# A change to a kernel

A Trainium2 kernel in Tile. Each change is traced through the code before it is run; then its result is given, and at the end why.

## The inputs

The reference program's inputs, by name, type and shape:

~~~text
x: float32 [4, 56, 56, 256]
L0_conv_wq: float32 [256, 256]
L0_conv_bq: float32 [256]
L0_conv_wk: float32 [256, 256]
L0_conv_bk: float32 [256]
L0_conv_wv: float32 [256, 256]
L0_conv_bv: float32 [256]
L0_conv_wo: float32 [256, 256]
L0_conv_bo: float32 [256]
L1_conv_global_feat: float32 [8, 256]
L1_conv_pos: float32 [8, 1024, 3]
L1_conv_W_adj: float32 [256, 256]
L1_conv_W_aff: float32 [256, 256]
L1_conv_b_aff: float32 [256]
L1_conv_ln_gamma: float32 [256]
L1_conv_ln_beta: float32 [256]
L2_conv_w_qkv: float32 [256, 768]
L2_conv_b_qkv: float32 [768]
L2_conv_w_proj: float32 [256, 256]
L2_conv_b_proj: float32 [256]
L2_conv_rpb0: float32 [4, 13, 13]
L2_conv_rpb1: float32 [4, 13, 13]
L3_conv_qkv_weight: float32 [768, 256]
L3_conv_qkv_bias: float32 [768]
L3_conv_proj_weight: float32 [256, 256]
L3_conv_proj_bias: float32 [256]
L3_conv_rel_bias_table: float32 [169, 8]
L3_conv_rel_index: int32 [2401]
~~~

## The kernel

This version passes the check below. Parts that the changes do not touch are left out, as marked.

~~~python
from contextlib import ExitStack
import numpy as np
import concourse.bass as bass
import concourse.tile as tile
from concourse import mybir
from concourse._compat import with_exitstack
from concourse.masks import make_identity
FP = mybir.dt.float32
I32 = mybir.dt.int32
AF = mybir.ActivationFunctionType
ALU = mybir.AluOpType
AX = mybir.AxisListType
# ... lines 13 to 15 left out
T = S * S
C = 256
P = 128
CC = C // P
# ... lines 20 to 22 left out
NCH = 7
CH = T // NCH
# ... lines 25 to 52 left out
    at = 0
# ... lines 54 to 68 left out
    out, at = {}, 0
# ... lines 70 to 78 left out
    out, at = {}, 0
# ... lines 80 to 99 left out
    for (a, b), (y0, (x0, x1), (r0, nr), (c0, n), nk, second, at) in types.items():
# ... lines 101 to 141 left out
def fused_blocks(ctx: ExitStack, tc: tile.TileContext, d: dict):
    nc = tc.nc
    out = d["out"]
    const = ctx.enter_context(tc.tile_pool(name="const", bufs=1))
# ... lines 146 to 173 left out
    bv0, bv2, bv3, baff, gamma, beta = (bc[:, i, :] for i in range(6))
# ... lines 175 to 197 left out
    with tc.tile_pool(name="setup", bufs=1) as sp:
        def toeplitz(dst, src, n, rows_q, first, mask):
# ... lines 200 to 205 left out
            for h in range(4):
# ... lines 207 to 211 left out
                step = 512 // n
                for k in range(0, nk, step):
# ... lines 214 to 217 left out
                    mv = mk.rearrange("p (k c) -> p k c", c=n)
                    mv = mv.to_broadcast([QT, kk, n]) if mv.shape[1] == 1 else mv[:, k:k + kk, :]
# ... lines 220 to 258 left out
    def group_stats(pool):
        st = pool.tile([P, CC, NCH, 6], FP, name="gn_st")
        mv = pool.tile([P, CC, 2], FP, name="gn_mv")
# ... lines 262 to 267 left out
        pm = ps_m()
# ... lines 269 to 278 left out
    def normalise(dst, src, gst, h):
        nc.vector.tensor_scalar(dst, src, gst[:, h, 0:1], gst[:, h, 1:2], ALU.subtract, ALU.mult)
    def project(w, col, rhs, n):
        pm = ps_m()
# ... lines 283 to 307 left out
            at = pool.tile([KP, 4 * QT], FP, tag="at", name="at", bufs=3)
# ... lines 309 to 338 left out
    def layer0():
        with tc.tile_pool(name="l0", bufs=1) as big, tc.tile_pool(name="l0w", bufs=2) as pool:
# ... lines 341 to 349 left out
                xn = pool.tile([P, CC, 8, PAD], FP, tag="xn", name="xn0")
# ... lines 351 to 371 left out
                xn = pool.tile([P, CC, 8 * PAD], FP, tag="xn", name="xnq0")
# ... lines 373 to 393 left out
    def layer1():
        with tc.tile_pool(name="l1", bufs=1) as big, tc.tile_pool(name="l1w", bufs=2) as pool:
# ... lines 396 to 398 left out
            for c in range(NCH):
                cols = slice(c * CH, (c + 1) * CH)
                x1 = pool.tile([P, CC, CH], FP, tag="x1", name="x1")
                sq = pool.tile([P, CC, CH], FP, tag="sq", name="sq", bufs=1)
# ... lines 403 to 421 left out
            for t in range(NT):
# ... lines 423 to 447 left out
                    at = pool.tile([QT, 4 * QT], FP, tag="at", name="at1", bufs=3)
# ... lines 449 to 465 left out
                mv = pool.tile([QT, 2], FP, tag="mv", name="mv1")
# ... lines 467 to 469 left out
                rstd = pool.tile([QT, 1], FP, tag="rstd", name="rstd")
                nc.gpsimd.tensor_tensor(rstd, mv[:, 1:2], mhalf[:QT, 0:1], ALU.pow)
                nc.vector.tensor_scalar(y, y, mv[:, 0:1], rstd, ALU.subtract, ALU.mult)
                nc.gpsimd.tensor_tensor(y, y, gamma[:QT], ALU.mult)
                nc.gpsimd.tensor_tensor(y, y, beta[:QT], ALU.add)
                nc.vector.scalar_tensor_tensor(y, y, 0.01, y, ALU.mult, ALU.max)
# ... lines 476 to 482 left out
    def layer2():
        with tc.tile_pool(name="l2", bufs=1) as big, tc.tile_pool(name="l2w", bufs=2) as pool:
# ... lines 485 to 494 left out
            for c in range(NCH):
                n = min(10, S - 8 * c)
                xn = pool.tile([P, CC, 10 * S], FP, tag="xn", name="xn2")
                for h in range(CC):
                    normalise(xn[:, h, :n * S], xT[:, h, 8 * c * S:(8 * c + n) * S], gst, h)
# ... lines 500 to 506 left out
                for t0 in range(0, len(tiles), 4):
                    pm = ps_m()
                    sizes = []
                    for j, (slot, r, nr) in enumerate(tiles[t0:t0 + 4]):
# ... lines 511 to 513 left out
                        sizes.append(nr * S)
# ... lines 515 to 522 left out
                for slot, r0, nr in sets:
                    xp = pool.tile([P, CC, 2, 2, 4 * G2], FP, tag="xp", name="xp2", bufs=1)
                    for h in range(CC):
                        for a in range(2):
                            src = xT[:, h, r0 * S:(r0 + 2 * nr) * S].rearrange("p (i a j b) -> p a b i j", a=2, b=2, j=G2)
                            normalise(xp[:, h, a, :, :nr * G2].rearrange("p b (i j) -> p b i j", j=G2), src[:, a], gst, h)
# ... lines 529 to 537 left out
            for g in range(NCH):
                xn = pool.tile([P, CC, 10 * S], FP, tag="xn", name="xnq2")
# ... lines 540 to 542 left out
                for h in range(CC):
                    normalise(xn[:, h, :CH], xT[:, h, g * CH:(g + 1) * CH], gst, h)
# ... lines 545 to 549 left out
                for i in range(4):
# ... lines 551 to 554 left out
                    elif t >= NT - 2:
# ... lines 556 to 561 left out
                    a, b = divmod(i, 2)
# ... lines 563 to 565 left out
                    elif g == NCH - 1:
# ... lines 567 to 573 left out
                    for head in range(0, 4, 2):
                        mk = m1 if nr1 == 8 else m1e[:, :, e1:e1 + 7, :]
                        attend(pool, 8 * S, head, (
# ... lines 577 to 579 left out
                            [(u * QT, n, lambda h, slot=slot, n=n: v1[:n, slot, h * HD:(h + 1) * HD])
                             for u, (slot, n) in enumerate(vt1)],
                        ), po, sums)
                    for head in range(4, 8, 2):
                        attend(pool, 8 * S, head, (
# ... lines 585 to 587 left out
                            [(u * QT, n, lambda h, slot=slot, n=n: v2[:n, a, b, slot, (h - 4) * HD:(h - 3) * HD])
                             for u, (slot, n) in enumerate(vt2)],
# ... lines 590 to 598 left out
    def layer3(store_rows):
        with tc.tile_pool(name="l3", bufs=1) as big, tc.tile_pool(name="l3w", bufs=2) as pool:
            gst = group_stats(big)
            for wr in range(8):
# ... lines 603 to 610 left out
                xn = pool.tile([P, CC, WC], FP, tag="xn", name="xn3")
                for h in range(CC):
                    for w, x in pieces(xn[:, h, :].rearrange("p (w i j) -> p w i j", i=7, j=7), h):
                        normalise(w, x, gst, h)
# ... lines 615 to 635 left out
                for head in range(0, NH, 2):
# ... lines 637 to 652 left out
                    nc.gpsimd.tensor_tensor(lg, lg, mx.to_broadcast([98, 2, 4, 98]), ALU.subtract)
# ... lines 654 to 660 left out
                        at = pool.tile([98, WC], FP, tag="at", name="at3", bufs=3)
# ... lines 662 to 676 left out
                for _, n, r0 in rows:
                    store_rows(r0, n)
    for b in range(NIMG):
# ... lines 680 to 685 left out
        layer1()
# ... lines 687 to 689 left out
def direct_blocks(ctx: ExitStack, tc: tile.TileContext, d: dict, watch):
    nc = tc.nc
    const = ctx.enter_context(tc.tile_pool(name="dconst", bufs=1))
    dram = ctx.enter_context(tc.tile_pool(name="ddram", bufs=1, space=bass.MemoryType.DRAM))
    ps = None
    no_step = lambda: None
    stream_of = [[d["x"][b] for b in range(NIMG)]]
    stream_of += [[dram.tile([C, T], FP, name=f"x{l}_{b}") for b in range(NIMG)] for l in range(1, 4)]
# ... lines 698 to 706 left out
    bv0, bv2, bv3, baff, gamma, beta = (bc[:, i, :] for i in range(6))
# ... lines 708 to 717 left out
    def psum_tile(tag, bufs, banks=1):
        shape = [P, 512] if banks == 1 else [P, banks, 512]
        return ps.tile(shape, FP, tag=tag, name="ps_" + tag, bufs=bufs)
# ... lines 721 to 727 left out
    parts_of = [NCH, NB0, NCH, 2 * NSB]
    raw = [[const.tile([P, CC, n, 6], FP, name=f"st{l}_{b}") for b in range(NIMG)] for l, n in enumerate(parts_of)]
    stats, pending = {}, []
    seen_parts = {}
    def add_stats(l, b, i, x):
        if l < 4:
# ... lines 734 to 736 left out
            if seen_parts[l, b] == parts_of[l]:
                pending.extend(group_stats(l, b))
    def group_stats(l, b):
        st = raw[l][b]
        mv = const.tile([P, CC, 2], FP, name=f"mv{l}_{b}")
        gst = const.tile([P, CC, 2], FP, name=f"gst{l}_{b}")
        dv = const.tile([P, CC], FP, name=f"dv{l}_{b}")
        def channels():
            for h in range(CC):
                nc.vector.bn_aggr(out=mv[:, h, :], in_=st[:, h].rearrange("p a b -> p (a b)"))
        def mean():
            pm = ps_m()
            nc.tensor.matmul(pm[:, :CC], lhsT=group, rhs=mv[:, :, 0], start=True, stop=True)
            nc.vector.tensor_copy(gst[:, :, 0], pm[:, :CC])
            nc.vector.tensor_tensor(dv, mv[:, :, 0], gst[:, :, 0], ALU.subtract)
            nc.vector.tensor_tensor(dv, dv, dv, ALU.mult)
            nc.vector.tensor_tensor(dv, dv, mv[:, :, 1], ALU.add)
# ... lines 754 to 762 left out
    def step_stats():
        if pending:
            pending.pop(0)()
    def known(l, b):
        while (l, b) not in stats:
            pending.pop(0)()
        return stats[l, b]
    def normalise(dst, src, gst, h):
        nc.vector.tensor_scalar(dst, src, gst[:, h, 0:1], gst[:, h, 1:2], ALU.subtract, ALU.mult)
    def project(w, col, rhs, n):
        pm = ps_m()
# ... lines 774 to 783 left out
        pm = ps_m()
# ... lines 785 to 793 left out
    def value_tiles(v, a, c, n, xn, w, bias, dst):
        t0, t1 = c * n // P, (c + 1) * n // P if (c + 1) * n < T else -(-T // P)
        pm = ps_m()
        sizes = [min(P, T - t * P) for t in range(t0, t1)]
        mine = sizes[2 * a:2 * a + 2]
        for j, k in enumerate(mine):
# ... lines 800 to 803 left out
        for k in sorted(set(mine)):
            js = [j for j, kj in enumerate(mine) if kj == k]
# ... lines 806 to 819 left out
    def attend_quads(pool, units):
        def logits(w):
# ... lines 822 to 824 left out
            for u, (k, q, *_) in enumerate(w["pieces"]):
# ... lines 826 to 833 left out
            nc.gpsimd.tensor_tensor(ev[1], ev[1], w["emask"].to_broadcast([nk, 2, nu * nq]), ALU.mult)
        def products(w):
            nk, nq = w["nk"], w["nq"]
            for k in range(2):
                for u, (_, _, v, start, stop) in enumerate(w["pieces"]):
# ... lines 839 to 843 left out
        held, done = None, no_step
        for w in units:
            logits(w)
            done()
            w["fill"]()
            if held:
                products(held)
                done = held["done"]
            held = w
        done()
        products(held)
        held["done"]()
    def attend_pairs(pool, units):
        def logits(w):
# ... lines 858 to 861 left out
            for i, (k, q, _) in enumerate(w["quads"]):
# ... lines 863 to 866 left out
            for a in range(2):
# ... lines 868 to 873 left out
                else:
                    nc.scalar.activation(ev, sv, AF.Exp)
                    nc.gpsimd.tensor_tensor(parts(ev), parts(ev), w["emask"], ALU.mult)
                w["e"].append(e)
# ... lines 878 to 884 left out
        def products(w):
            nk, nq = w["nk"], w["nq"]
            for k in range(2):
                for i, (_, _, v) in enumerate(w["quads"]):
# ... lines 889 to 895 left out
        held = None
        for w in units:
            logits(w)
            if held:
                both(held)
            w["fill"]()
            if held:
                products(held)
                held["done"]()
            held = w
        both(held)
        products(held)
        held["done"]()
    def spread(units, steps):
        n = len(units)
        for i, w in enumerate(units):
            mine = steps[i * len(steps) // n:(i + 1) * len(steps) // n]
            w["fill"] = lambda mine=mine: [f() for f in mine]
            yield w
    def lazily(make, i, n):
        made = []
        return [lambda k=k: (made or made.extend(make(i)), made[k]()) for k in range(n)]
    hr = lambda j: slice(j * HD, (j + 1) * HD)
    def layer0(early, big, pool, brief):
        types, width = tile_types()
        xs, looks = {}, {}
        def load(r, held=xs, tag="x"):
            b, g = divmod(r, NCH)
            held[r] = brief.tile([P, CC, CH], FP, tag=tag, name="x0", bufs=3 if tag == "x" else 4)
            nc.sync.dma_start(out=held[r], in_=tokens_of(0, b, g * CH, CH))
        def first_look(r):
            add_stats(0, *divmod(r, NCH), looks.pop(r))
        q = {(0, i): brief.tile([P, CC, BT], FP, tag="q", name="q0", bufs=6) for i in range(3)}
        for r in (3, 4, 5, 6, 0, 1, 2):
            load(r, *(() if r < 3 else (looks, "xs")))
# ... lines 931 to 934 left out
        known(0, 0)
# ... lines 936 to 947 left out
        def prepare(r):
            c = r % NCH
            xn = xns[r] = brief.tile([P, CC, CH + P // 2], FP, tag="xn", name="xn0")
            x = xs.pop(r)
            at = left(c, CH)
            for h in range(CC):
                normalise(xn[:, h, at:at + CH], x[:, h, :], known(0, r // NCH), h)
# ... lines 955 to 958 left out
            if 3 < r + 2 < NIMG * NCH:
                load(r + 2)
        def project_rows(r):
            b, g = divmod(r, NCH)
            xn = xns.pop(r)
            at = left(g, CH)
            v = brief.tile([P, 4, C], FP, tag="v", name="v0", bufs=1)
            def values(a):
                value_tiles(v, a, g, CH, xn, wv, bv0, vd[b])
# ... lines 968 to 974 left out
            def queries(m):
                pm = project(wq, m * P, lambda h: xn[:, h, at:at + CH], CH)
                y = 8 * g
                while y < 8 * (g + 1):
# ... lines 979 to 985 left out
            return [lambda f=f, m=m: f(m) for f in (values, keys, queries) for m in range(2)]
        def pair(r, t):
            b, g = divmod(r, NB0)
            ty = (tile_type(g, NB0), tile_type(t, NTC))
            (r0, _), (x0, x1) = key_range(TR * g, TR * (g + 1)), COLS[t:t + 2]
            _, _, (_, nr), _, nk, second, at = types[ty]
            c0, n = key_range(x0, x1)
            nq = TR * (x1 - x0)
            kk = (kE if t in (0, NTC - 1) else kI)[:, :, t // 2].rearrange("p q r c -> p q (r c)")
            qq = q[b, g].rearrange("p q (r c) -> p q r c", c=S)[:, :, :, x0:x1]
            box = {}
            def gather():
                box["o"] = psum_tile("o", 2)
                box["v"] = pool.tile([P, 2, C], FP, tag="vp", name="vp0", bufs=3)
                src = vd[b][:, :]
                for u, k0 in enumerate((0, second)):
                    for p, y, x, rows, cols in row_runs(k0, nk, n):
                        nc.sync.dma_start(out=box["v"][p:p + rows * cols, u, :], in_=bass.AP(
                            src.tensor, src.offset + ((r0 + y) * S + c0 + x) * C, [[S * C, rows], [C, cols], [1, C]]))
            def finish():
                pv = box["o"][:, :4 * nq].rearrange("p (q k c) -> p q k c", q=CC, c=nq)
                rs = pool.tile([P, CC * QT], FP, tag="rs", name="rs0")[:, :CC * nq]
                rv = rs.rearrange("p (q c) -> p q c", q=CC)
                if ty == (1, 1):
                    nc.vector.reciprocal(rv, pv[:, :, 1, :])
                else:
                    nc.vector.tensor_tensor(
                        rv, pv[:, :, 1, :],
                        outside[:, 3 * ty[0] + ty[1]:3 * ty[0] + ty[1] + 1, :nq].to_broadcast([P, CC, nq]), ALU.add)
                    nc.vector.reciprocal(rv, rv)
                seen_by_row(pool, rs, NTC * r + t)
                nc.vector.tensor_tensor(
                    attns[r].rearrange("p q (r c) -> p q r c", c=S)[:, :, :, x0:x1],
                    pv[:, :, 0, :].rearrange("p q (r c) -> p q r c", c=x1 - x0),
                    rs.rearrange("p (q r c) -> p q r c", q=CC, c=x1 - x0), ALU.mult)
            def quad(hq):
# ... lines 1022 to 1024 left out
                return (keys, lambda j: qq[hr(j), hq],
                        lambda j, u: box["v"][:nk, u, (4 * hq + j) * HD:(4 * hq + j + 1) * HD])
            m = [m0t[:nk, a:a + 1, at:at + 2 * nq].rearrange("p (o i) c -> p o i c", o=1).to_broadcast([nk, 2, 2, 2 * nq])
                 for a in range(2)]
            return dict(quads=[quad(0), quad(1)], nk=nk, nq=nq, mask=m[0], emask=m[1], first=gather, done=finish,
                        o=lambda k, i: box["o"][:, (2 * i + k) * nq:(2 * i + k + 1) * nq])
        def project_out(r):
            b, g = divmod(r, NB0)
            x = pool.tile([P, CC, BT], FP, tag="xr", name="xr0")
            nc.sync.dma_start(out=x, in_=tokens_of(0, b, g * BT, BT))
            def step(m):
                pm = project(wo, m * P, lambda h: attns[r][:, h, :], BT)
                nc.vector.scalar_tensor_tensor(x[:, m, :], pm, bo0[:, m:m + 1], x[:, m, :], ALU.add, ALU.add)
                if m:
                    add_stats(1, b, g, x)
                    nc.sync.dma_start(out=tokens_of(1, b, g * BT, BT), in_=x)
            return [lambda m=m: step(m) for m in range(CC)]
        def stream():
            n = NIMG * NCH
            rows = []
            for c in range(2, n):
                rows += lazily(project_rows, c, 6)
                rows.append(lambda c=c: prepare(c + 1) if c + 1 < n else None)
            look_at = {}
            for b in range(NIMG - 1):
                for i in range(NCH):
                    look_at.setdefault(NB0 * b + min(i // 2 + (b == 0), 3), []).append((b + 1) * NCH + i)
            gone = 0
            for r in range(NIMG * NB0):
                b, g = divmod(r, NB0)
                to = min(len(rows), (7 * (7 * r + 12)) // 8)
                steps, gone = rows[gone:to], to
                steps += [lambda i=i: first_look(i) for i in sorted(looks)]
                steps.append(lambda r=r: [load(i, looks, "xs") for i in look_at.get(r + 1, [])])
                for i in range(3 if g > 3 or g == 0 else 0):
                    steps.insert(2 * i, step_stats)
                if r:
                    steps += table[:3]
                    if len(table) in (1, 2, 3):
                        steps.append(tables.close)
                    del table[:3]
                    at = (len(steps) + 1) // 2
                    steps[at:at] = project_out(r - 1)
                attns[r] = pool.tile([P, CC, BT], FP, tag="attn", name="attn0")
                yield from spread([pair(r, t) for t in range(NTC)], steps)
        for r in range(3):
            prepare(r)
            if r == 0:
                load(3)
            if r < 2:
                for step in project_rows(r):
                    step()
# ... lines 1077 to 1081 left out
        for step in project_out(NIMG * NB0 - 1):
            step()
    def layer1(early, big, pool, late, next_layer):
        NB, REST = divmod(T, P)
        NC4 = NB // 4
        nonlocal m_bufs
        m_bufs = 1
        w_aff = weight(early, "waff", C)
        acc = big.tile([P, NB, C + 1], FP, name="acc")
        racc = big.tile([P, C + 1], FP, name="racc")
        xnT = big.tile([P, CC, (NB + 1) * P], FP, name="xnT")
        xw = big.tile([P, NB + 1, C + 1], FP, name="xw")
        xdr = big.tile([P, CC, P], FP, name="xdr")
        offd = big.tile([P, P], FP, name="offd")
        nc.vector.tensor_scalar(offd, ident, -1.0, 1.0, ALU.mult, ALU.add)
        nc.vector.memset(xw[:, :, C:], -1.0)
        def tokens(b, c, ps_a=ps_m):
            tiles = range(4 * c, min(4 * c + 4, NB + 1))
            k, m = P, len(tiles)
# ... lines 1101 to 1119 stand in the diff
                    for h in range(CC):
                        nc.tensor.matmul(pm[:k, i:i + 1], lhsT=sq[:, h, i * P:i * P + k], rhs=ones[:, 0:1],
                                         start=(h == 0), stop=(h == CC - 1))
                nc.vector.tensor_scalar_max(rn[:k, :m, 0], pm[:k, :m], TINY * TINY)
                nc.gpsimd.tensor_tensor(rn[:k, :m, 0], rn[:k, :m, 0], mhalf[:k, 0:1].to_broadcast([k, m]), ALU.pow)
                nc.gpsimd.tensor_tensor(
                    dg[:k, :m, :k], ident[:k, :k].rearrange("p (o q) -> p o q", o=1).to_broadcast([k, m, k]),
                    rn[:k, :m, :].to_broadcast([k, m, k]), ALU.mult)
            def values(i0):
                pm = ps_a()
                mm = min(2, m - i0)
                for i in range(i0, i0 + mm):
                    for h in range(CC):
                        nc.tensor.matmul(pm[:k, (i - i0) * C:(i - i0 + 1) * C], lhsT=box["x"][:, h, i * P:i * P + k],
                                         rhs=w_aff[:, h, :], start=(h == 0), stop=(h == CC - 1))
                evac(i0 // 2, xw[:k, 4 * c + i0:4 * c + i0 + mm, :C],
                     pm[:k, :mm * C].rearrange("p (a b) -> p a b", b=C))
            def unit_length():
                pm = ps_a()
                nc.tensor.matmul(pm[:, :n].rearrange("p (m k) -> p m k", k=k), lhsT=ones[:k, :], rhs=box["dg"][:k, :m, :k],
                                 start=True, stop=True)
                nc.vector.tensor_tensor(xnT[:, :, 4 * c * P:4 * c * P + n], box["x"][:, :, :n],
                                        pm[:, :n].rearrange("p (o k) -> p o k", o=1).to_broadcast([P, CC, n]), ALU.mult)
# ... lines 1143 to 1149 stand in the diff
            xd[j] = pool.tile([P, CC, P], FP, tag="xd", name="xd", bufs=3)
            for h in range(CC):
                nc.gpsimd.tensor_scalar_mul(xd[j][:, h, :], xnT[:, h, j * P:(j + 1) * P], adj[:, h:h + 1])
        def logits(b, j, first, last):
            n = (last - first) * P
            s = psum_tile("s", 2)
            for h in range(CC):
                nc.tensor.matmul(s[:, :n], lhsT=xd[j][:, h, :], rhs=xnT[:, h, first * P:last * P],
                                 start=(h == 0), stop=(h == CC - 1))
            e = pool.tile([P, 512], FP, tag="e", name="e1", bufs=3)
            nc.scalar.activation(e[:, :n], s[:, :n], AF.Exp, scale=5.0)
# ... lines 1161 to 1167 stand in the diff
            else:
                touched.add((b, i))
                copy(acc[:, i, :], pv[:, :C + 1])
        def rest_logits(q):
            s = psum_tile("s", 2)
# ... lines 1173 to 1181 left out
            for h in range(CC):
                nc.tensor.matmul(s[:REST, :REST], lhsT=xdr[:, h, :REST], rhs=xnT[:, h, NB * P:NB * P + REST],
                                 start=(h == 0), stop=(h == CC - 1))
            own = pool.tile([REST, REST], FP, tag="own", name="own", bufs=1)
            nc.scalar.activation(own, s[:REST, :REST], AF.Exp, scale=5.0)
            nc.gpsimd.tensor_tensor(own, own, offd[:REST, :REST], ALU.mult)
            return e, own
        def rest_transposed(e):
            at = pool.tile([P, 512], FP, tag="at", name="at1")
# ... lines 1191 to 1195 left out
        def rest_products(b, q, e, own, at):
            po = psum_tile("o", 2)
            for i in range(4):
                pv = [psum_tile("v", 2) for a in range(2)]
                for a in range(2):
                    half = slice(a * REST, (a + 1) * REST)
                    nc.tensor.matmul(pv[a][:, :C + 1], lhsT=e[half, i * P:(i + 1) * P], rhs=xw[half, NB, :], start=True, stop=True)
                for a in range(2):
                    add_up(b, 8 * q + 4 * a + i, pv[a], (nc.vector.tensor_copy, nc.scalar.copy)[a])
# ... lines 1205 to 1210 stand in the diff
                nc.vector.tensor_copy(racc, po[:, :C + 1])
            else:
                nc.vector.tensor_tensor(racc, racc, po[:, :C + 1], ALU.add)
        def transposed(b, j, first, last, e):
            at = pool.tile([P, 512], FP, tag="at", name="at1")
# ... lines 1216 to 1224 left out
        def products(b, j, first, last, e, at):
# ... lines 1226 to 1229 left out
            def by_row(i):
                nc.tensor.matmul(out[j][:, :C + 1], lhsT=e[:, col(i)] if i == j else at[:, col(i)],
                                 rhs=xw[:, i, :], start=(i == j), stop=(i == NB - 1))
# ... lines 1233 to 1236 left out
            rows = list(range(first, last))
            if first == j:
                by_row(rows.pop(0))
            for n, i in enumerate(others):
# ... lines 1241 to 1256 stand in the diff
            nc.gpsimd.tensor_tensor(u[:n], xw[:n, j, :C], baff[:n], ALU.add)
            if j < NB:
                nc.vector.tensor_tensor(y, out[j][:, :C + 1], acc[:, j, :], ALU.add)
            else:
                nc.vector.tensor_copy(y[:n], racc[n:])
                nc.vector.tensor_tensor(y[:n], y[:n], racc[:n], ALU.add)
            nc.vector.reciprocal(rd[:n], y[:n, C:])
            y = y[:n, :C]
            nc.vector.scalar_tensor_tensor(y, y, rd[:n], u[:n], ALU.mult, ALU.add)
            st = pool.tile([P, 6], FP, tag="st", name="st1")
            mv = pool.tile([P, 2], FP, tag="mv", name="mv1")
            nc.vector.bn_stats(out=st[:n], in_=y)
            nc.vector.bn_aggr(out=mv[:n], in_=st[:n])
# ... lines 1270 to 1279 stand in the diff
                    nc.tensor.transpose(pt[:, h * n:(h + 1) * n], y[:, h * P:(h + 1) * P], ident[:n, :n])
                pt = pt[:, :CC * n].rearrange("p (h q) -> p h q", h=CC)
                t0 = j * P
                while t0 < j * P + n:
                    c = t0 // CH
                    t1 = min(j * P + n, (c + 1) * CH)
                    x = residual(b, c)
                    xv = x[:, :, t0 - c * CH:t1 - c * CH]
                    nc.vector.tensor_tensor(xv, xv, pt[:, :, t0 - j * P:t1 - j * P], ALU.add)
                    full[b, c] = full.get((b, c), 0) + t1 - t0
                    if full[b, c] == CH:
# ... lines 1291 to 1296 stand in the diff
            if b == 0:
                units += [(b, None, q) for q in range(2)]
            for j in range(NB):
                units += [(b, j, i, min(i + 4, NB)) for i in range(j, NB, 4)]
                if j == 0:
                    units.append((b, None, 2))
                if b + 1 < NIMG and 0 <= j - 20 < 2:
                    units.append((b + 1, None, j - 20))
# ... lines 1305 to 1333 stand in the diff
                for c in (NC4, 2 * w[2], 2 * w[2] + 1):
                    now((w[0], c))
                return rest_logits(w[2])
            now((w[0], (w[3] - 1) // 4))
            return logits(*w)
        e = begin(units[0])
        for k, w in enumerate(units):
            b, j, first = w[:3]
            if first == j:
# ... lines 1343 to 1346 left out
                if (b, j) == (NIMG - 2, 8):
                    small += [(done + 20, step, None) for step in next_layer()]
# ... lines 1349 to 1354 left out
            if j is None:
                rest_products(b, first, *e, at)
                done += 4
                if first == NC4 // 2 - 1:
                    last_add = finish(b, NB)
            else:
# ... lines 1361 to 1369 stand in the diff
        xs = held["xs"] = {}
        def load(i):
            b, c = divmod(i, 2 * NSB)
            xs[i] = early.tile([P, CC, WC2], FP, tag="x", name="x2")
            nc.sync.dma_start(out=xs[i], in_=tokens_of(2, b, c * WC2, WC2))
        held["load"] = load
        load(0)
        held["w"] = weight(early, "wqkv2", 3 * C)
        bias = held["bias"] = early.tile([P, 4, w1 + w2], FP, name="bias2", bufs=1)
        for a in (1, 0):
            nc.sync.dma_start(out=bias[:, 2 * a:2 * a + 2, :], in_=d["bias2"][:, 2 * a:2 * a + 2, :])
        def exponential(h, i):
            part = bias[:, h, i * (w1 + w2) // 3:(i + 1) * (w1 + w2) // 3]
            nc.scalar.activation(part, part, AF.Exp)
        return [lambda h=h, i=i: exponential(h, i) for h in (2, 3) for i in range(3)]
    def layer2(held, big, pool, brief, last_steps):
        nonlocal m_bufs
        m_bufs = 2
        xs, load, w_qkv, bias = (held[n] for n in ("xs", "load", "w", "bias"))
# ... lines 1389 to 1396 left out
        def prepare(i):
            b, c = divmod(i, 2 * NSB)
            x = xs.pop(i)
            if i + 1 < NIMG * 2 * NSB:
                load(i + 1)
            xn = xns[i] = brief.tile([P, CC, 448], FP, tag="xn", name="xn2")
            at = left(c, WC2)
            for h in range(CC):
                normalise(xn[:, h, at:at + WC2], x[:, h, :], known(2, b), h)
# ... lines 1406 to 1409 left out
        def project_rows(i):
            b, c = divmod(i, 2 * NSB)
            xn = xns.pop(i)
# ... lines 1413 to 1417 left out
            def values(a):
                value_tiles(v, a, c, WC2, xn, w_qkv[:, :, 2 * C:], bv2, vd[b])
# ... lines 1420 to 1439 left out
            return [lambda f=f, m=m: f(m) for f in (values, keys, queries) for m in range(2)]
        def pair(r, m, i):
            im, g = divmod(r, NSB)
            box = {}
# ... lines 1444 to 1451 left out
            else:
                n, y, at0 = G2, g, w1
                a, b = divmod(i, 2)
# ... lines 1455 to 1457 left out
            _, ways, (_, nr), nc_, nk, second, at = (types2 if m else types1)[tile_type(y, n // TR), 0 if m else i % 2]
# ... lines 1459 to 1463 left out
            def gather():
                box["o"] = psum_tile("o", 2)
                box["v"] = pool.tile([P, 2, 2, P], FP, tag="vp", name="vp2", bufs=3)
                src = vd[im][:, :]
                for t in range(2):
# ... lines 1469 to 1473 left out
                    for u, k0 in enumerate((0, second)):
                        for p, ky, kx, rows, some in row_runs(k0, nk, nc_):
                            nc.sync.dma_start(out=box["v"][p:p + rows * some, t, u, :], in_=bass.AP(
                                src.tensor, src.offset + v0 + ky * sr + kx * sc, [[sr, rows], [sc, some], [1, P]]))
            def finish():
                pv = box["o"][:, :4 * nq].rearrange("p (t k c) -> p t k c", t=2, c=nq)
                rs = pool.tile([P, 2 * QT], FP, tag="rs", name="rs2")[:, :2 * nq]
                nc.vector.reciprocal(rs.rearrange("p (t c) -> p t c", t=2), pv[:, :, 1, :])
                seen_by_row(pool, rs, NIMG * NB0 * NTC + 8 * r + 4 * m + i)
                dst = view(attns[r])
                if cols[0][1] == cols[1][0]:
                    nc.vector.tensor_tensor(
                        dst[:, :, cols[0][0]:cols[1][1]].rearrange("p r (t c) -> p t r c", t=2),
                        pv[:, :, 0, :].rearrange("p t (r c) -> p t r c", c=nw),
                        rs.rearrange("p (t r c) -> p t r c", t=2, c=nw), ALU.mult)
                else:
                    for t, (x0, x1) in enumerate(cols):
                        nc.vector.tensor_tensor(dst[:, :, x0:x1], pv[:, t, 0, :].rearrange("p (r c) -> p r c", c=nw),
                                                rs[:, t * nq:(t + 1) * nq].rearrange("p (r c) -> p r c", c=nw), ALU.mult)
            def quad(t):
# ... lines 1494 to 1496 left out
                return keys, lambda j: qq[hr(j), :, cols[t][0]:cols[t][1]], lambda j, u: box["v"][:nk, t, u, hr(j)]
# ... lines 1498 to 1500 left out
            return dict(quads=[quad(0), quad(1)], nk=nk, nq=nq, mask=both(0), emask=both(2), first=gather, done=finish,
                        o=lambda k, t: box["o"][:, (2 * t + k) * nq:(2 * t + k + 1) * nq])
        def project_out(r):
            b, g = divmod(r, NSB)
            def step(y, m, box={}):
                c = 2 * g + y
                if m == 0:
                    box["x"] = pool.tile([P, CC, WC2], FP, tag="xr", name="xr2")
                    nc.sync.dma_start(out=box["x"], in_=tokens_of(2, b, c * WC2, WC2))
                x = box["x"]
                pm = project(w_p, m * P, lambda h: attns[r][:, h, y * WC2:(y + 1) * WC2], WC2)
                nc.vector.scalar_tensor_tensor(x[:, m, :], pm, bp2[:, m:m + 1], x[:, m, :], ALU.add, ALU.add)
                if m:
                    add_stats(3, b, c, x)
                    nc.sync.dma_start(out=tokens_of(3, b, c * WC2, WC2), in_=x)
            return [lambda m=m, y=y: step(y, m) for y in range(2) for m in range(CC)]
        def stream():
            n = NIMG * NSB
            for r in range(n):
                attns[r] = pool.tile([P, CC, 2 * WC2], FP, tag="attn", name="attn2")
                work = [[] for _ in range(8)]
                for y, i in enumerate((2 * r + 3, 2 * r + 4)):
                    if i < 2 * n:
                        v0, v1, k0, k1, q0, q1 = lazily(project_rows, i, 6)
                        for a, steps in enumerate(((v0, k0), (v1, q0), (k1,), (q1,))):
                            work[4 * y + a] += steps
                    if i + 1 < 2 * n:
                        work[4 * y + 3].append(lambda i=i: prepare(i + 1))
                if r:
                    for u, step in zip((2, 3, 6, 7), project_out(r - 1)):
                        work[u].append(step)
                for u in (1, 4, 5):
                    work[u].append(step_stats)
                for u, w in enumerate(pair(r, m, i) for i in range(4) for m in range(2)):
                    w["fill"] = lambda steps=work[u]: [f() for f in steps]
                    yield w
        prepare(0)
        for i in range(3):
            prepare(i + 1)
            for step in project_rows(i):
                step()
                if i and last_steps:
                    last_steps.pop(0)()
        for step in last_steps:
            step()
        attend_pairs(pool, stream())
        for step in project_out(NIMG * NSB - 1):
            step()
    m3d = dram.tile([98, 2, NH, 4, 98], FP, name="m3d")
    def table_steps(big, pool):
# ... lines 1551 to 1580 left out
        def mask(ty):
# ... lines 1582 to 1585 left out
            mv = m.rearrange("p (q j) k -> p q j k", j=4)[:, :, 2:4]
            nc.scalar.activation(mv, mv, AF.Exp)
# ... lines 1588 to 1590 left out
    def check_sizes(pool):
        pos = pool.tile([P, d["pos"].shape[1]], FP, name="pos")
        nc.sync.dma_start(out=pos, in_=d["pos"])
        nc.vector.tensor_tensor(pos, pos, pos, ALU.mult)
        nc.vector.tensor_scalar(pos, pos, POS_MAX ** 2, 2 * SUM_MAX, ALU.is_gt, ALU.mult)
        nc.vector.tensor_reduce(watch[1][:, 2 * CC:2 * CC + 1], pos, AX.X, ALU.add)
        nc.vector.tensor_tensor(pos[:, :CC], adj, adj, ALU.mult)
        nc.vector.tensor_scalar(pos[:, :CC], pos[:, :CC], ADJ_MAX ** 2, 2 * SUM_MAX, ALU.is_gt, ALU.mult)
        nc.vector.tensor_reduce(watch[1][:, 2 * CC + 1:], pos[:, :CC], AX.X, ALU.add)
    def layer3(early, big, pool, brief):
        def image_rows(wr):
            return [(0, 7, 7 * wr + 3)] if wr < 7 else [(0, 4, S - 4), (4, 3, 0)]
        def transfer(l, r, x, out):
            b, wr = divmod(r, 8)
# ... lines 1605 to 1608 left out
        def load(r):
            xs[r] = early.tile([P, CC, WC], FP, tag="x", name="x3")
            transfer(3, r, xs[r], 0)
        load(0)
        w_qkv = weight(early, "wqkv3", 3 * C)
# ... lines 1614 to 1622 left out
        def prepare(r):
            x = xs.pop(r)
            if r + 1 < NIMG * 8:
                load(r + 1)
            xn = xns[r] = early.tile([P, CC, WC], FP, tag="xn", name="xn3")
            for h in range(CC):
                for w, xv in parts(xn[:, h, :], x[:, h, :]):
                    normalise(w, xv, known(3, r // 8), h)
        def project_rows(r):
            xn = xns.pop(r)
# ... lines 1633 to 1642 left out
            def values(a):
                value_rows(v, a, 98, xn, w_qkv[:, :, 2 * C:], bv3)
            return [lambda f=f, m=m: f(m) for m in range(2) for f in (keys, queries, values)]
        def quad(r, hq):
            b, wr = divmod(r, 8)
            qT, kT, v = qkv[r]
            box = {}
            def output(k, u):
                if k + u == 0:
                    box["o"] = psum_tile("o", 1, 2)
                return box["o"][:, k, u * 98:(u + 1) * 98]
            def finish():
                rs = pool.tile([P, WC], FP, tag="rs", name="rs3")
                nc.vector.reciprocal(rs, box["o"][:, 1, :WC])
                seen(rs)
                nc.vector.scalar_tensor_tensor(attns[r][:, hq, :], box["o"][:, 0, :WC], 1.0, rs, ALU.mult, ALU.mult,
                                               accum_out=watch[2][:, 2 * r + hq:2 * r + hq + 1])
# ... lines 1660 to 1665 left out
            return dict(pieces=[piece(u) for u in range(4)], nk=98, nq=98, width=WC, mask=mk[:, 0:2, :],
                        emask=mk[:, 2:4, :], sum=watch[2][:98, i:i + 1], o=output, first=no_step, done=finish)
        def project_out(r):
            x = pool.tile([P, CC, WC], FP, tag="xr", name="xr3")
            transfer(3, r, x, 0)
            def step(m):
                pm = project(w_p, m * P, lambda h: attns[r][:, h, :], WC)
                pr = pool.tile([P, WC], FP, tag="pr", name="pr3")
                nc.scalar.activation(pr, pm, AF.Identity, bias=bp3[:, m:m + 1])
                for w, xv in parts(pr, x[:, m, :]):
                    nc.gpsimd.tensor_tensor(xv, xv, w, ALU.add)
                if m:
                    transfer(4, r, x, 1)
            return [lambda m=m: step(m) for m in range(CC)]
        def stream():
            n = NIMG * 8
            for r in range(n):
# ... lines 1683 to 1685 left out
                for hq in range(CC):
                    steps = out[hq:hq + 1] + rows[3 * hq:3 * hq + 3]
                    if hq and r + 2 < n:
                        steps.append(lambda r=r: prepare(r + 2))
                    steps.append(step_stats)
                    w = quad(r, hq)
                    w["fill"] = lambda steps=steps: [f() for f in steps]
# ... lines 1693 to 1695 left out
        for step in project_rows(0):
            step()
        attend_quads(pool, stream())
        for r in range(NIMG * 8 - 2, NIMG * 8):
            for step in project_out(r):
                step()
    E = mybir.EngineType
    def run(l, layer, fixed, kinds):
        nonlocal ps
        with ExitStack() as pools:
            own = [pools.enter_context(pool_of(l, k)) for k in kinds]
            ps = pools.enter_context(tc.tile_pool(name=f"dpsum{l}", bufs=2, space=PSUM, reuse_waits="tile"))
            if fixed:
                pools.enter_context(tc.manual_schedule(engines=fixed))
            return layer(own)
    def pool_of(l, k):
        return tc.tile_pool(name=f"d{l}" + ("e", "", "w", "l")[k], bufs=(2, 1, 2, 2)[k],
                            side="right" if l % 2 else "left", reuse_waits="tile")
    run(0, lambda own: layer0(*own), None, range(4))
# ... lines 1715 to 1721 stand in the diff
    nc = tc.nc
    n = len(watch)
    t = pool.tile([P, n + 2], FP, name="bounds")
    for i, w in enumerate(watch):
        nc.vector.tensor_reduce(t[:, i:i + 1], w, AX.X, ALU.add)
    nc.vector.tensor_tensor(t[:, :n], t[:, :n], t[:, :n], ALU.mult)
# ... lines 1728 to 1734 left out
def _bias2(rpb, n):
    types, width = window_types(n)
    m = np.full((P, 4, width), NEG, np.float32)
    for y1, tiles, (r0, _), nc_, nk, second, at in types.values():
        for x1, x2 in tiles:
            qr, qc = np.divmod(np.arange(TR * (x2 - x1)), x2 - x1)
            y, x, c0 = y1 + qr, x1 + qc, window_range(x1, x2, n)[0]
            y0, x0 = np.clip(y - 3, 0, n - 7), np.clip(x - 3, 0, n - 7)
            for u, k0 in enumerate((0, second)):
                kr, kc = np.divmod(k0 + np.arange(nk), nc_)
                ky, kx = (r0 + kr)[:, None], (c0 + kc)[:, None]
                ok = (ky >= y0) & (ky <= y0 + 6) & (kx >= x0) & (kx <= x0 + 6)
# ... lines 1747 to 1751 left out
def _arrays(i):
# ... lines 1753 to 1763 left out
    b2, b3 = np.asarray(i["L2_conv_b_qkv"]), np.asarray(i["L3_conv_qkv_bias"])
    g["vec"] = f(np.stack([col(v) for v in (
        i["L0_conv_bk"], i["L0_conv_bo"], b2[C:2 * C], i["L2_conv_b_proj"], b3[C:2 * C], i["L3_conv_proj_bias"],
        np.diagonal(np.asarray(i["L1_conv_W_adj"])), i["L0_conv_bq"], b2[:C], b3[:C])], axis=1))
    g["bc"] = f(np.stack([np.asarray(v) for v in (
        i["L0_conv_bv"], b2[2 * C:], b3[2 * C:], i["L1_conv_b_aff"], i["L1_conv_ln_gamma"], i["L1_conv_ln_beta"])]))
# ... lines 1770 to 1804 left out
~~~

## The check

Each version is built for the chip and then run in the instruction-level simulator with its race detector on. The run must end, and the outputs must be finite and agree with the reference within bounds. A version can fail by a data race, a semaphore race, a deadlock, NaN or inf, wrong values, a read of memory that it has not written, or a refusal by the build. The simulator fills memory that was never written with NaN and refuses most reads of bytes that still belong to an earlier tile. Tile gives a tile its slot at its first write; tiles of one tag take their slots in the order in which the code first writes them, while other ready work may be reordered; a deadlock over slots is found when the kernel is built.

## Change 1, to the kernel above

~~~diff
--- before.py
+++ after.py
@@ -1101,19 +1101,19 @@
             n = m * P
             box = {}
             def load():
-                x = early.tile([P, CC, 512], FP, tag="x", name="x1")
+                x = box["x0"] = early.tile([P, CC, 512], FP, tag="x", name="x1")
                 if c < NC4:
                     nc.sync.dma_start(out=x[:, :, :n], in_=tokens_of(1, b, 4 * c * P, n))
                 else:
                     for i in range(2):
                         nc.sync.dma_start(out=x[:, :, i * REST:(i + 1) * REST], in_=tokens_of(1, b, NB * P, REST))
-                x1 = box["x"] = early.tile([P, CC, 512], FP, tag="xn", name="xn1")
-                sq = box["sq"] = x
-                for h in range(CC):
-                    normalise(x1[:, h, :n], x[:, h, :n], known(1, b), h)
-                nc.scalar.activation(sq[:, :, :n], x1[:, :, :n], AF.Square)
+                box["x"] = early.tile([P, CC, 512], FP, tag="xn", name="xn1")
+            def normal(h):
+                normalise(box["x"][:, h, :n], box["x0"][:, h, :n], known(1, b), h)
+                if h:
+                    nc.scalar.activation(box["x0"][:, :, :n], box["x"][:, :, :n], AF.Square)
             def lengths():
-                pm, sq = ps_a(), box["sq"]
+                pm, sq = ps_a(), box["x0"]
                 rn = early.tile([P, 4, 1], FP, tag="rn", name="rn")
                 dg = box["dg"] = early.tile([P, 4, P], FP, tag="dg", name="dg", bufs=1)
                 for i, t in enumerate(tiles):
@@ -1143,7 +1143,7 @@
                 if c == NC4:
                     for h in range(CC):
                         nc.gpsimd.tensor_scalar_mul(xdr[:, h, :], xnT[:, h, NB * P:], adj[:, h:h + 1])
-            return [load, lengths] + [lambda i=i: values(i) for i in range(0, m, 2)] + [unit_length]
+            return [load], [lambda h=h: normal(h) for h in range(CC)], [lengths] + [lambda i=i: values(i) for i in range(0, m, 2)] + [unit_length]
         xd, out, xr = {}, {}, {}
         y_rest = late.tile([REST, C + 1], FP, name="yr", bufs=1)
         def scaled(j):
@@ -1161,7 +1161,24 @@
             if first == j:
                 nc.gpsimd.tensor_tensor(e[:, :P], e[:, :P], offd, ALU.mult)
             return e
-        touched = set()
+        touched, open_tiles = set(), []
+        ticks, due = [], []
+        ticked = 0
+        def settle(tile):
+            while open_tiles and open_tiles[0] <= tile:
+                add = next((a for a in small if a[2] == -1), None)
+                if add:
+                    small.remove(add)
+                    add[1]()
+                else:
+                    due.pop(0)[1]()
+        def tick():
+            nonlocal ticked
+            ticked += 1
+            if due and due[0][0] <= ticked:
+                due.pop(0)[1]()
+            elif ticks:
+                ticks.pop(0)()
         def add_up(b, i, pv, copy=nc.vector.tensor_copy):
             if (b, i) in touched:
                 nc.vector.tensor_tensor(acc[:, i, :], acc[:, i, :], pv[:, :C + 1], ALU.add)
@@ -1205,6 +1222,7 @@
                 for a in range(2):
                     nc.tensor.matmul(po[a * REST:(a + 1) * REST, :C + 1], lhsT=at[:, i * P + a * REST:i * P + (a + 1) * REST],
                                      rhs=xw[:, 8 * q + 4 * a + i, :], start=(i == 0), stop=(i == 3 and (a == 1 or own is None)))
+                tick()
             if own is not None:
                 nc.tensor.matmul(po[:REST, :C + 1], lhsT=own, rhs=xw[:REST, NB, :], start=False, stop=True)
             if q == 0:
@@ -1241,16 +1259,24 @@
                 by_column(i)
                 if n:
                     by_row(rows.pop(0))
+                tick()
             for i in rows:
                 by_row(i)
         full = {}
         def residual(b, c):
             if (b, c) not in xr and c < NCH:
+                if NCH * b + c >= 3:
+                    b3, c3 = divmod(NCH * b + c - 3, NCH)
+                    settle((b3, min(((c3 + 1) * CH - 1) // P, NB - 1)))
                 xr[b, c] = late.tile([P, CC, CH], FP, tag="xr", name="xr1", bufs=3)
                 nc.sync.dma_start(out=xr[b, c], in_=tokens_of(1, b, c * CH, CH))
             return xr.get((b, c))
         def finish(b, j):
             n = P if j < NB else REST
+            if j < NB:
+                if len(open_tiles) > 4:
+                    settle(open_tiles[-5])
+                open_tiles.append((b, j))
             y = late.tile([P, C + 1], FP, tag="y", name="y", bufs=5) if j < NB else y_rest
             u = pool.tile([P, C], FP, tag="u", name="u")
             rd = pool.tile([P, 1], FP, tag="rd", name="rd")
@@ -1270,10 +1296,14 @@
             nc.vector.tensor_scalar_add(mv[:n, 1:2], mv[:n, 1:2], LN_EPS)
             rstd = pool.tile([P, 1], FP, tag="rstd", name="rstd")
             nc.gpsimd.tensor_tensor(rstd[:n], mv[:n, 1:2], mhalf[:n, 0:1], ALU.pow)
-            nc.vector.tensor_scalar(y, y, mv[:n, 0:1], rstd[:n], ALU.subtract, ALU.mult)
-            nc.gpsimd.tensor_tensor(y, y, gamma[:n], ALU.mult)
-            nc.gpsimd.tensor_tensor(y, y, beta[:n], ALU.add)
-            nc.vector.scalar_tensor_tensor(y, y, 0.01, y, ALU.mult, ALU.max)
+            def normal():
+                nc.vector.tensor_scalar(y, y, mv[:n, 0:1], rstd[:n], ALU.subtract, ALU.mult)
+                nc.gpsimd.tensor_tensor(y, y, gamma[:n], ALU.mult)
+                nc.gpsimd.tensor_tensor(y, y, beta[:n], ALU.add)
+            def leaky():
+                nc.vector.scalar_tensor_tensor(y, y, 0.01, y, ALU.mult, ALU.max)
+                if j < NB:
+                    small.append((done + 3, add, -1))
             def add():
                 pt = ps_m()
                 for h in range(CC):
@@ -1291,6 +1321,12 @@
                         add_stats(2, b, c, x)
                         nc.sync.dma_start(out=tokens_of(2, b, c * CH, CH), in_=x)
                     t0 = t1
+                if j < NB:
+                    open_tiles.remove((b, j))
+                if j == NB - 1:
+                    last_add()
+            due.extend([(ticked + 2, normal), (ticked + 5, leaky)])
+            due.sort(key=lambda a: a[0])
             return add
         units = []
         for b in range(NIMG):
@@ -1305,29 +1341,39 @@
         turn = iter(range(6 * (NC4 + 1)))
         fresh = [tokens(0, c, lambda: psum_tile(*(("v", 2), ("o", 2), ("t", 1), ("s", 2))[next(turn) % 4])) for c in range(NC4 + 1)]
         for c in range(2):
-            fresh[c].pop(0)()
+            fresh[c][0].pop()()
         for c in range(NC4 + 1):
-            for step in fresh[c]:
+            for step in fresh[c][1] + fresh[c][2]:
                 step()
             if c + 2 <= NC4:
-                fresh[c + 2].pop(0)()
+                fresh[c + 2][0].pop()()
         small, done = [], 0
+        normals = {}
+        def ready(chunk):
+            for step in normals.pop(chunk, []):
+                if step in ticks:
+                    ticks.remove(step)
+                    step()
         def small_step():
-            for i, (when, step, _) in enumerate(small):
+            for i, (when, step, chunk) in enumerate(small):
                 if when <= done:
                     small.pop(i)
+                    if chunk and chunk != -1:
+                        ready(chunk)
                     return step()
             step_stats()
         def now(chunk):
+            ready(chunk)
             for item in [a for a in small if a[2] == chunk]:
                 small.remove(item)
                 item[1]()
         def replace(b, c):
             if b < NIMG:
-                for item in [a[2] for a in small if a[2]]:
+                for item in [a[2] for a in small if a[2] not in (None, -1)]:
                     now(item)
-                load, *steps = tokens(b, c)
+                (load,), normals[b, c], steps = tokens(b, c)
                 load()
+                ticks.extend([no_step] * 4 + normals[b, c])
                 small[:0] = [(done + 8, step, (b, c)) for step in steps]
         def begin(w):
             if w[1] is None:
@@ -1361,9 +1407,10 @@
                 products(*w, e, at)
                 done += w[3] - first
                 if w[3] == NB:
-                    adds = [finish(b, j)] + ([last_add] if j == NB - 1 else [])
-                    small += [(done + 6, add, None) for add in adds]
+                    finish(b, j)
             e = ahead
+        while ticks or due:
+            tick()
         return [step for _, step, _ in small]
     (types1, w1), (types2, w2) = window_types(S), window_types(G2)
     def layer2_ahead(early, held):
@@ -1715,7 +1762,7 @@
     with pool_of(2, 0) as early, ExitStack() as ends:
         late = ends.enter_context(pool_of(1, 3))
         held = {}
-        last_steps = run(1, lambda own: layer1(*own, late, lambda: layer2_ahead(early, held)), {E.PE}, range(3))
+        last_steps = run(1, lambda own: layer1(*own, late, lambda: layer2_ahead(early, held)), {E.PE, E.DVE}, range(3))
         run(2, lambda own: layer2(held, *own, last_steps), None, range(1, 4))
     run(3, lambda own: layer3(*own), {E.PE, E.DVE, E.Activation, E.Pool}, range(4))
 def unsafe(tc, pool, watch, flag):
~~~

### Trace

1. The hunks in order.
 - `tokens`: `load` now only loads `x0` (tag "x") and creates `box["x"]` (tag "xn"). `normal(h)` normalises one half, and at h=1 writes the square of `box["x"]` over `x0`. `lengths` reads `box["x0"]`. The return value becomes three lists.
 - New state: `open_tiles`, `ticks`, `due`, `ticked`, `settle`, `tick`.
 - `rest_products` calls `tick()` four times; `products` calls it once per entry of `others`.
 - `residual` (tag "xr", 3 slots) and `finish` (tag "y", 5 slots) call `settle`.
 - `finish` defers `normal` and `leaky` through `due`. The affected pool tags are "mv" and "rstd".
 - `add` removes its tile from `open_tiles` and runs `last_add` at j = NB-1.
 - The prologue, `ready`, `small_step`, `now` and `replace` use the new lists.
 - The unit loop calls only `finish(b, j)`; a final `while ticks or due: tick()` is added.
 - Layer 1 runs with `{E.PE, E.DVE}` fixed instead of `{E.PE}`.

2. Sizes. `T = S * S`, and `y = 8 * g` up to `8 * (g + 1)` over 7 groups gives S = 56 and T = 3136. Then CH = 448, NB = 24, REST = 64, NC4 = 6.

3. Do `tokens` readers still see written bytes? In the prologue `fresh[c][0].pop()()` loads, then `[1] + [2]` runs normal(0), normal(1), lengths, values and unit_length. The square covers both halves and stands at h=1, after both normalisations in the code, so its reads and its overwrite of `x0` follow data dependencies. `lengths` reads `x0` after that square. For replaced chunks, `small_step` and `now` call `ready(chunk)` first, which runs any normal still in `ticks`, in list order. `x0` for `n = m * P` columns is loaded as before. This closes.

4. Do the names resolve? `settle` and `leaky` use `small` and `done`, which are bound in `layer1` before the first `finish`. `tick` declares `nonlocal ticked`. `y`, `mv`, `rstd`, `n` and `j` are locals of each `finish` call, so the deferred closures hold their own objects, and `y` is already the slice `y[:n, :C]`. `last_add` is set by the `(b, None, 2)` unit, long before tile 23's `add`. No late-binding fault.

5. "y" slots: can a sixth y be first written before an add is traced? `if len(open_tiles) > 4: settle(open_tiles[-5])` leaves four open tiles before the new one is written, and `open_tiles.remove((b, j))` stands at the end of `add`. Five slots suffice. For "xr", the fourth chunk calls `settle` up to tile `((c3 + 1) * CH - 1) // P`; for chunk 3, c3 = 0 and that is 447 // 128 = 3, the last tile touching chunk 0. Closed.

6. "mv" slots: who reads mv, and when? `layer1` receives `own` for kinds 0, 1, 2 as early, big, pool, so `pool` has `(2,1,2,2)[2]` = 2 buffers. `mv = pool.tile([P, 2], FP, tag="mv", name="mv1")` gives no count of its own. `nc.vector.bn_aggr(out=mv[:n], ...)` is traced at once in `finish`, whereas the last reader, `nc.vector.tensor_scalar(y, y, mv[:n, 0:1], rstd[:n], ...)`, is now in `normal`, due at `ticked + 2`. The question is whether two later `finish` calls can precede it. Then the third mv would need the first one's slot while its reader stands later in the fixed Vector order.

7. Where ticks come from. `tick` is new, so unchanged left-out lines cannot call it. Callers are `rest_products` (4), `products` (one per `others`) and the final loop. The definition of `others` is left out, but its use fixes it: `by_column` adds to other rows' acc, while the diagonal is covered by `by_row` with `e`, and `rows` is empty after the pop for j = 23. Hence `others` is the tiles of the unit except j. Counts: j=18 has 3+2, j=19 has 3+1, j=20 has 3, j=21 has 2, j=22 has 1, j=23 has 0.

8. First image. Rest units of the next image follow j=20 and j=21, giving 4 extra ticks each. With t = ticked at finish(21), normal(21) runs at t+2 inside the second rest unit. Finish(22) and finish(23) then both come at t+5. Tile 23's mv takes tile 21's slot, whose reader is already traced. Image 1's j=0 unit then gives ticks t+6 to t+8, running normal(22) and normal(23) before the next finish. Closed here.

9. Middle trip, j=0 with the rest. Finish(0), then 4 rest ticks, so normal(0) is traced before finish(b, NB). Later j before the tail have many ticks each, and the tail goes as in step 8. Closed.

10. Last image, where `b + 1 < NIMG` is false and no rest units intervene. Let T0 be ticked at finish(18).
 - T0: leaky(17) has just run (due T0). Finish(18) sets normal 18 at T0+2, leaky 18 at T0+5.
 - j=19, ticks T0+1 to T0+4: normal(18) at +2. Finish(19): normal +6, leaky +9.
 - j=20, ticks +5 to +7: leaky(18), normal(19), nothing due. Finish(20): normal +9, leaky +12.
 - j=21, ticks +8, +9: leaky(19) at +9; it sorts ahead of normal(20), also +9. Finish(21): normal +11, leaky +14; its mv takes tile 19's slot, already read.
 - j=22, tick +10: normal(20). Finish(22) takes tile 20's mv slot, already read.
 - j=23: no tick. Finish(23) traces bn_aggr into mv, needing tile 21's slot. Normal(21), due +11, is still in `due`.

11. Could `settle` trace normal(21) first? At finish(23) at most tiles 18 to 22 are open, so `open_tiles[-5]` is at the earliest tile 18. Leaky(18) ran at +5, so if tile 18 is still open its add is in `small` with mark -1 and `settle` takes that, not `due`. That add reaches chunk 5, whose residual would settle only to tile (3*448-1)//128 = 10, already closed. Nothing else pops `due`. `small_step` runs no entry of `due`.

12. Consequence. Normal(21) is traced only in `while ticks or due: tick()`, after finish(23). On the fixed Vector order, `bn_aggr` of tile 23 precedes it. That bn_aggr needs the slot of mv 21, which is released only after normal(21) has read it. The Trainium skill ("PSUM — Partial Sum Buffer") states the Vector queue is strict FIFO, so the later reader cannot pass. With `E.DVE` in the fixed set the scheduler cannot move it ahead either. "rstd", also 2 slots, has the same shape, with its GpSimd write waiting on normal(21).

13. Remaining place: the new operands. `normal` and `leaky` contain the same SBUF instructions as the removed lines, on the same engines, and no PSUM operand on GpSimd is added. Closed.

14. Weighing. The token split, y and xr slots and names close. The mv cycle at the tail of the last image follows from counts alone and is independent of timing, so it should be met as a slot deadlock when the kernel is built, before any value is computed.

Verdict before the run: it deadlocks (chance of passing: 7 in 100).

### Result

The version deadlocked.

~~~text
DeadlockException: Deadlock detected!
Tile mv1_22965 (needed by I-22967, InstBNStatsAggregate from kernel.py::1295) is waiting for a slot of tag 'mv' of pool 'd1w' (bufs=2); all of that tag's slots are held by mv1_22911, mv1_22948.
Tile xn2_23060 (needed by I-23063, InstTensorCopy from kernel.py::1455) is waiting for a slot of tag 'xn' of pool 'd2l' (bufs=2); all of that tag's slots are held by xn2_23015, xn2_23020.
Tile x2_23127 (needed by I-23128, InstDMACopy from kernel.py::1421) is waiting for a slot of tag 'x' of pool 'd2e' (bufs=2); all of that tag's slots are held by x2_23018, x2_23058.
Tile xr2_24560 (needed by I-24561, InstDMACopy from kernel.py::1556) is waiting for a slot of tag 'xr' of pool 'd2w' (bufs=2); all of that tag's slots are held by xr2_23934, xr2_24245.
Tile ps_m_23050 (needed by I-23051, InstMatmult from kernel.py::775) is waiting for a slot of tag 'm' of pool 'dpsum2' (bufs=2); all of that tag's slots are held by ps_m_23036, ps_m_23043.
If the tiles on a line above must be live at the same time, raise bufs= for their tag or give some of them another tag.
  line 1848, in kernel: nc = _build(arrays)
  line 1832, in _build: with tile.TileContext(nc) as tc:
~~~

## Trying a fix

Steps 10 to 12 found this: mv1_22965 is the mv of finish(23), wanted by its bn_stats/bn_aggr group, while mv1_22911 and mv1_22948 fit tiles 21 and 22. Three normals overlap, so "mv" needs three slots; "rstd" lives as long and gets three too.

~~~diff
--- before.py
+++ after.py
@@ -1291,9 +1291,9 @@
             nc.vector.scalar_tensor_tensor(y, y, rd[:n], u[:n], ALU.mult, ALU.add)
             st = pool.tile([P, 6], FP, tag="st", name="st1")
-            mv = pool.tile([P, 2], FP, tag="mv", name="mv1")
+            mv = pool.tile([P, 2], FP, tag="mv", name="mv1", bufs=3)
             nc.vector.bn_stats(out=st[:n], in_=y)
             nc.vector.bn_aggr(out=mv[:n], in_=st[:n])
             nc.vector.tensor_scalar_add(mv[:n, 1:2], mv[:n, 1:2], LN_EPS)
-            rstd = pool.tile([P, 1], FP, tag="rstd", name="rstd")
+            rstd = pool.tile([P, 1], FP, tag="rstd", name="rstd", bufs=3)
             nc.gpsimd.tensor_tensor(rstd[:n], mv[:n, 1:2], mhalf[:n, 0:1], ALU.pow)
             def normal():
~~~

At the last finish(23) only normals 21, 22 and 23 are pending, so three slots suffice; elsewhere ticks drain sooner. The added space is one small tile per tag. The other message lines concern layer 2 pools and are likely waits behind the stuck Vector order. A hidden fault could remain in the late lookup of last_add in add, should image 0's tile 23 still be open when the next rest finish runs. Chance of passing: 84 in 100.

The patched version passed the check.

The run confirms that the slot deadlock is gone; the patched version was not run on a chip. The patch cures the fault and keeps the deferral, for one more small slot per tag. "its bn_stats/bn_aggr group" is too wide: `bn_stats` writes `st`, and `bn_aggr` alone asks for `mv`. No run tested `rstd` at 2 slots beside `mv` at 3, so that hunk is not proven necessary. The late lookup of `last_add` caused no failure here.

## Why change 1 failed

A tile's slot is free only after its last use, here its last reader. Where a manual schedule fixes an engine's order, a last reader on that engine must stand ahead of any write on that engine that needs the slot. Tile's slot rule and `{E.PE, E.DVE}` give this. Before the change, the reader stood inside `finish`, ahead of the next tile's write, so two slots were enough.

On a chip. The build stops while the instructions are being ordered, so no program exists and nothing reaches a chip.

The trace in hindsight. Step 10 decided it.

Step 11's "Nothing else pops `due`" holds only if `tick`, counted in step 10, is set aside, since `tick` runs `due.pop(0)[1]()` too. No tick falls between finish(22) and finish(23), so the count stands. Its last sentence passes over one call: an add that `small_step` runs calls `residual`, which calls `settle` for a chunk not yet in `xr`. In this window the tiles it would settle to, 13 at the latest, are already closed, so it pops nothing from `due`.

Step 7 rests on the left-out definition of `others`, step 2 on an inferred S = 56, and step 8 on more than one image; the result fits these but does not prove them. Step 12 leans first on the chip's strict FIFO queue, whereas the manual schedule of Vector, which it names second, already fixes the order when building.

Step 12 also gives `rstd` "the same shape". Its write is on GpSimd, outside the fixed set. The printed lines show nothing ahead of normal(21) on Vector that waits for that write, so it waits without closing a cycle of its own. The patched version gives `rstd` three slots all the same.

To carry over. When a tile's last reader is deferred to a tick queue on an engine with manual schedule, count the tiles of its tag, from its own on, that are first written before that reader, and compare with the tag's slots. Do this wherever ticks are few, as at the loop's tail.
